# A change to a kernel

A Trainium2 kernel in Tile for eight cores. Each change is traced through the code before it is run; then its result is given, and at the end why.

## The inputs

From the reference program:

~~~python
kernel_name = 'mk_conv_attn_hybrid_d2_conv_nchw256_r2_8e67aa'
~~~

The reference program's inputs, by name, type and shape, before any split over the cores:

~~~text
x: bfloat16 [2, 128, 32, 32]
L0_conv_gn_weight: bfloat16 [128]
L0_conv_gn_bias: bfloat16 [128]
L0_conv_qkv_weight: bfloat16 [384, 128]
L0_conv_out_weight: bfloat16 [128, 128]
L0_conv_out_bias: bfloat16 [128]
L1_attn_Wk: bfloat16 [128, 128]
L1_attn_bk: bfloat16 [128]
L1_attn_Wq: bfloat16 [128, 128]
L1_attn_bq: bfloat16 [128]
L1_attn_Wv: bfloat16 [128, 128]
L1_attn_bv: bfloat16 [128]
L1_attn_Wr: bfloat16 [128, 128]
L1_attn_br: bfloat16 [128]
L1_ffn_Wr: bfloat16 [128, 8]
L1_ffn_br: bfloat16 [8]
L1_ffn_ln_g: bfloat16 [8, 128]
L1_ffn_ln_b: bfloat16 [8, 128]
L1_ffn_W1: bfloat16 [8, 128, 512]
L1_ffn_b1: bfloat16 [8, 512]
L1_ffn_W2: bfloat16 [8, 512, 128]
L1_ffn_b2: bfloat16 [8, 128]
~~~

## The kernel

This version passes the check below.

~~~python
import math
import ml_dtypes
import numpy as np
import concourse.bass as bass
from concourse import mybir
AF = mybir.ActivationFunctionType
ALU = mybir.AluOpType
AX = mybir.AxisListType
BF = mybir.dt.bfloat16
F32 = mybir.dt.float32
I32 = mybir.dt.int32
RG = [list(range(8))]
EPS = 1e-5
SAFE = 1e30
HALF_BITS = int(np.float32(0.5).view(np.int32))
def input_shard_spec():
    return {}
def kernel(tc, ins, outs):
    nc = tc.nc
    out = outs[0]
    PE, ACT, DVE, POOL, SP = (mybir.EngineType.PE, mybir.EngineType.Activation, mybir.EngineType.DVE,
                              mybir.EngineType.Pool, mybir.EngineType.SP)
    eye = np.eye(128, dtype=np.float32)
    hmask = np.kron(np.eye(8), np.ones((16, 16))).astype(np.float32)
    one0 = np.zeros((128, 128), np.float32)
    one0[0, :] = 1.0
    cb = np.concatenate([eye, np.ones((128, 128), np.float32), one0, hmask], axis=1)
    cbf_d = nc.inline_tensor(cb.astype(ml_dtypes.bfloat16), name="cbf")
    gmask = np.kron(np.eye(16), np.full((8, 8), 1.0 / 8192)).astype(np.float32)
    hm4 = np.kron(np.eye(4), np.ones((32, 1))).astype(np.float32)
    cfm = np.concatenate([gmask, hm4, hm4 / math.sqrt(128.0), np.full((128, 2), -0.5, np.float32), np.full((128, 1), EPS, np.float32),
                          np.full((128, 5), 1.0, np.float32)], axis=1)
    cf_d = nc.inline_tensor(cfm, name="cf32")
    with (
        tc.sbuf_pool(name="const", bufs=1) as cp,
        tc.sbuf_pool(name="work", bufs=2) as wp,
        tc.psum_pool(name="psT", bufs=4) as psT,
        tc.psum_pool(name="psM", bufs=4) as psM,
        tc.manual_schedule(engines={PE, ACT, DVE, POOL}),
    ):
        def mm_tile(shape, dt=F32):
            return psM.tile(shape, dt, name="mm", tag="mm")
        def bank(shape):
            return psT.tile(shape, F32, name="t", tag="t")
        def nosync(a, b):
            tc.add_manual_dep(a.ins, b.ins.name,
                              mybir.DependencyInfo(mybir.DependencyClass.NoSync, mybir.DependencyReason.DATA),
                              reason="engine order")
        x_sb = [cp.tile([128, 1024], BF, name=f"x{b}") for b in range(2)]
        xv = ins["x"][:].rearrange("b c h w -> b c (h w)")
        cbf = cp.tile([128, 512], BF, name="cbf_sb")
        qkvw = cp.tile([32, 4, 3, 128], BF, name="qkvw")
        rows = cp.tile([32, 128], BF, name="rows")
        rows2 = cp.tile([32, 128], BF, name="rows2")
        row0 = cp.tile([128, 2, 128], BF, name="row0")
        cf = cp.tile([128, 144], F32, name="cf_sb")
        wsm = cp.tile([128, 5, 128], BF, name="wsm")
        w1_sb = cp.tile([128, 8, 512], BF, name="w1_sb")
        w2_sb = cp.tile([128, 8, 512], BF, name="w2_sb")
        xo = cp.tile([128, 2, 128], BF, name="xo")
        b1_sb = cp.tile([128, 512], BF, name="b1_sb")
        wr_sb = cp.tile([128, 8], BF, name="wr_sb")
        fbr = cp.tile([128, 8], BF, name="fbr")
        b2_sb = cp.tile([8, 128], BF, name="b2_sb")
        ez = [cp.tile([128, 4, 2, 48], BF, name=f"ez{b}") for b in range(2)]
        va = [cp.tile([128, 8, 17], BF, name=f"va{b}") for b in range(2)]
        identf = cp.tile([128, 128], F32, name="identf")
        wrf = cp.tile([128, 8], F32, name="wrf")
        V = [cp.tile([128, 8, 4, 33], BF, name=f"v{b}") for b in range(2)]
        ident, onesb, one0b = cbf[:, 0:128], cbf[:, 128:256], cbf[:, 256:384]
        hmask3 = cbf[:, 384:512].rearrange("p (h v) -> p h v", h=8)
        gmaskf, mhalf, epst = cf[:, 0:128], cf[:, 136:138], cf[:, 138:139]
        onesf = cf[:, 139:140]
        nc.sync.dma_start(out=x_sb[0][:], in_=xv[0])
        nc.scalar.dma_start(out=cbf[:, 0:128], in_=cbf_d[:, 0:128])
        nc.scalar.dma_start(out=qkvw[:], in_=ins["L0_conv_qkv_weight"][:].rearrange("(n t d) c -> d n t c", n=4, t=3))
        nc.scalar.preload_act_table_set("natural_log_exp_and_others")
        zz = cp.tile([128, 640], BF, name="zz")
        nc.vector.memset(zz[:], 0.0)
        def spin(n):
            w = bank([128, 512])
            for _ in range(n):
                nc.tensor.matmul(w[:], lhsT=zz[:, 0:128], rhs=zz[:, 128:640], start=True, stop=True)
        nc.vector.memset(rows[:], 0.0)
        nc.vector.memset(rows2[:], 0.0)
        nc.vector.memset(row0[:], 0.0)
        nc.vector.memset(b1_sb[:], 0.0)
        nc.sync.dma_start(out=cf[:], in_=cf_d[:])
        for i, n in enumerate(["L0_conv_gn_weight", "L0_conv_gn_bias"]):
            nc.sync.dma_start(out=rows[i : i + 1, :], in_=ins[n][:].unsqueeze(0))
        nc.sync.dma_start(out=x_sb[1][:], in_=xv[1])
        nc.sync.dma_start(out=cbf[:, 128:512], in_=cbf_d[:, 128:512])
        for i, n in enumerate(["L0_conv_out_weight", "L1_attn_Wk", "L1_attn_Wq", "L1_attn_Wv", "L1_attn_Wr"]):
            nc.sync.dma_start(out=wsm[:, i, :], in_=ins[n][:])
        nc.sync.dma_start(out=rows2[8:16, :], in_=ins["L1_ffn_ln_g"][:])
        nc.sync.dma_start(out=rows2[16:24, :], in_=ins["L1_ffn_ln_b"][:])
        nc.sync.dma_start(out=wr_sb[:], in_=ins["L1_ffn_Wr"][:])
        nc.sync.dma_start(out=fbr[:], in_=ins["L1_ffn_br"][:].unsqueeze(0).broadcast_to([128, 8]))
        nc.sync.dma_start(out=b2_sb[:], in_=ins["L1_ffn_b2"][:])
        nc.sync.dma_start(out=b1_sb[0:8, :], in_=ins["L1_ffn_b1"][:])
        for hf in range(2):
            nc.sync.dma_start(out=w1_sb[:, 4 * hf : 4 * hf + 4, :],
                              in_=ins["L1_ffn_W1"][4 * hf : 4 * hf + 4].rearrange("e d h -> d e h"))
        for hf in range(2):
            nc.sync.dma_start(out=w2_sb[:, 4 * hf : 4 * hf + 4, :].rearrange("p e (hc d) -> p e hc d", hc=4),
                              in_=ins["L1_ffn_W2"][4 * hf : 4 * hf + 4].rearrange("e (p hc) d -> p e hc d", hc=4))
        pid = nc.gpsimd.partition_id()
        for i, n in enumerate(["L1_attn_br", "L1_attn_bv"]):
            nc.gpsimd.dma_start(out=rows2[i : i + 1, :], in_=ins[n][:].unsqueeze(0))
        nc.gpsimd.dma_start(out=row0[0:1, 0, :], in_=ins["L0_conv_out_bias"][:].unsqueeze(0))
        nc.gpsimd.dma_start(out=row0[0:1, 1, :], in_=ins["L1_attn_bq"][:].unsqueeze(0))
        def own(b):
            nc.gpsimd.tensor_copy(
                out=xo[:, b, :].unsqueeze(2),
                in_=x_sb[b][:].rearrange("p (d j) -> p d j", j=8)[:, :, bass.ds(pid, 1)])
        own(0)
        def pool_fill():
            own(1)
            for b in range(2):
                nc.gpsimd.memset(V[b][:, :, :, 32:33], 1.0)
            nc.gpsimd.tensor_copy(out=identf[:], in_=ident)
        def pool_fill2():
            for b in range(2):
                nc.gpsimd.memset(ez[b][:], 0.0)
                nc.gpsimd.memset(va[b][:, :, 16:17], 1.0)
        def pool_late():
            nc.gpsimd.tensor_copy(out=wrf[:], in_=wr_sb[:])
        G = cp.tile([128, 4, 128], BF, name="G")
        wvT = cp.tile([128, 128], BF, name="wvT")
        cols = cp.tile([128, 32], F32, name="cols")
        gbb = cp.tile([128, 1], BF, name="gbb")
        beta = cp.tile([128, 5], F32, name="beta")
        INV = 1.0 / math.sqrt(128.0)
        def s_w1():
            pt = mm_tile([128, 32], BF)
            nc.tensor.transpose(pt[:], rows[:], ident[0:32, 0:32])
            nc.vector.tensor_copy(out=cols[:], in_=pt[:])
            yield
            pgm = mm_tile([128, 4, 128])
            for h in range(4):
                nc.tensor.matmul(pgm[:, h, :], lhsT=qkvw[:, h, 0, :], rhs=qkvw[:, h, 1, :], start=True, stop=True)
            pt = mm_tile([128, 4, 32], BF)
            for h in range(4):
                nc.tensor.transpose(pt[:, h, :], qkvw[:, h, 2, :], ident[0:32, 0:32])
            nc.scalar.activation(out=G[:], in_=pgm[:], func=AF.Copy, scale=INV)
            pv = pt
            nc.vector.tensor_copy(out=gbb[:], in_=cols[:, 1:2])
            nc.vector.tensor_copy(out=wvT[:], in_=pv[:].rearrange("c h d -> c (h d)"))
            yield
            pt = mm_tile([128, 5])
            nc.tensor.matmul(pt[:, 0:1], lhsT=wvT[:], rhs=gbb[:], start=True, stop=True)
            for h in range(4):
                nc.tensor.matmul(pt[:, 1 + h : 2 + h], lhsT=G[:, h, :], rhs=gbb[:], start=True, stop=True)
            yield
            nc.vector.tensor_copy(out=beta[:], in_=pt[:])
            yield
        QK, XN, ON, T1, PKQ, ALLP, QT, R2, P1 = ([None, None] for _ in range(9))
        PAY = [cp.tile([128, 18], F32, name=f"pay{b}") for b in range(2)]
        T1J = cp.tile([128, 2, 128], F32, name="t1j")
        bad = cp.tile([128, 2], F32, name="bad")
        zr = [cp.tile([128, 4], F32, name=f"zr{b}") for b in range(2)]
        PT = [cp.tile([128, 8, 4, 128], BF, name=f"pT{b}") for b in range(2)]
        JUNK = cp.tile([128, 2, 1024], BF, name="junk")
        def s_gn(b):
            mv = wp.tile([128, 2], F32, name="gmv")
            gs = wp.tile([128, 6], F32, name="gs")
            nc.scalar.activation(out=JUNK[:, 0, :], in_=x_sb[b][:], func=AF.Square, accum_out=mv[:, 1:2])
            if b == 1:
                yield
            nc.vector.tensor_scalar(out=JUNK[:, 1, :], in0=x_sb[b][:], scalar1=1.0, scalar2=0.0, op0=ALU.mult, op1=ALU.add,
                                    accum_out=mv[:, 0:1])
            yield
            pg = mm_tile([128, 2])
            nc.tensor.matmul(pg[:], lhsT=gmaskf, rhs=mv[:], start=True, stop=True)
            yield
            nc.vector.tensor_copy(out=gs[:, 0:2], in_=pg[:])
            nc.vector.scalar_tensor_tensor(out=gs[:, 2:3], in0=gs[:, 0:1], scalar=gs[:, 0:1], in1=gs[:, 1:2],
                                           op0=ALU.mult, op1=ALU.subtract)
            xno = wp.tile([128, 128], BF, name="xno")
            xn = wp.tile([128, 1024], BF, name="xn")
            qk = wp.tile([128, 4, 128], BF, name="qk")
            QK[b], XN[b] = qk, xn
            half = [(xn[:, 512 * i : 512 * i + 512], x_sb[b][:, 512 * i : 512 * i + 512]) for i in range(2)]
            if b == 0:
                nc.scalar.activation(out=gs[:, 3:4], in_=gs[:, 2:3], func=AF.Ln, scale=-1.0, bias=epst)
                nc.scalar.activation(out=gs[:, 3:4], in_=gs[:, 3:4], func=AF.Exp, scale=-0.5)
            else:
                nc.gpsimd.tensor_scalar(out=gs[:, 3:4], in0=gs[:, 2:3], scalar1=-1.0, scalar2=EPS, op0=ALU.mult, op1=ALU.add)
                nc.gpsimd.tensor_tensor(out=gs[:, 3:4], in0=gs[:, 3:4], in1=mhalf[:, 0:1], op=ALU.pow)
            yield
            nc.vector.tensor_scalar(out=gs[:, 3:4], in0=gs[:, 3:4], scalar1=cols[:, 0:1], scalar2=None, op0=ALU.mult)
            nc.vector.tensor_scalar(out=xno[:], in0=xo[:, b, :], scalar1=gs[:, 0:1], scalar2=gs[:, 3:4], op0=ALU.subtract, op1=ALU.mult)
            nc.vector.tensor_scalar(out=half[0][0], in0=half[0][1], scalar1=gs[:, 0:1], scalar2=gs[:, 3:4],
                                    op0=ALU.subtract, op1=ALU.mult)
            yield
            ps = [mm_tile([128, 1, 128]), mm_tile([128, 3, 128])]
            for h in range(4):
                nc.tensor.matmul(ps[min(h, 1)][:, max(h - 1, 0), :], lhsT=G[:, h, :], rhs=xno[:], start=True, stop=True)
            for i in range(2):
                if b == 0 and i == 0:
                    nc.scalar.activation(out=qk[:, 0, :], in_=ps[0][:, 0, :], func=AF.Identity, bias=beta[:, 1:2])
                elif i == 0:
                    nc.vector.tensor_scalar(out=qk[:, 0, :], in0=ps[0][:, 0, :], scalar1=beta[:, 1:2], scalar2=None, op0=ALU.add)
                else:
                    nc.vector.tensor_tensor(out=qk[:, 1:4, :], in0=ps[1][:],
                                            in1=beta[:, 2:5].unsqueeze(2).broadcast_to([128, 3, 128]), op=ALU.add)
            yield
            nc.vector.tensor_scalar(out=half[1][0], in0=half[1][1], scalar1=gs[:, 0:1], scalar2=gs[:, 3:4],
                                    op0=ALU.subtract, op1=ALU.mult)
            yield
        def s_v(b):
            xn, v = XN[b], V[b]
            for i in range(2):
                pv = mm_tile([128, 4, 128])
                for t in range(4):
                    kt = 4 * i + t
                    nc.tensor.matmul(pv[:, t, :], lhsT=xn[:, 128 * kt : 128 * kt + 128], rhs=wvT[:],
                                     start=True, stop=True)
                yield
                nc.vector.tensor_copy(out=v[:, 4 * i : 4 * i + 4, :, 0:32], in_=pv[:].rearrange("p t (h d) -> p t h d", h=4))
                yield
        def s_t(b):
            xn, qk = XN[b], QK[b]
            for kt in range(8):
                t = bank([128, 4, 128])
                nc.tensor.matmul(t[:], lhsT=xn[:, 128 * kt : 128 * kt + 128], rhs=qk[:], start=True, stop=True)
                nc.scalar.activation(out=PT[b][:, kt, :, :], in_=t[:], func=AF.Exp)
                yield
        def pv_mm(po, pt_sb, v, kts):
            for kt in kts:
                for h in range(4):
                    nc.tensor.matmul(po[:, h, :], lhsT=pt_sb[:, kt, h, :], rhs=v[:, kt, h, :],
                                     start=(kt == 0 and h == 0), stop=(kt == 7 and h == 3))
        def normalise(po, on):
            rc = wp.tile([128, 4], F32, name="rc")
            nc.vector.reciprocal(rc[:].unsqueeze(2), po[:, :, 32:33])
            nc.vector.tensor_tensor(out=on[:], in0=po[:, :, 0:32], in1=rc[:].unsqueeze(2).broadcast_to([128, 4, 32]), op=ALU.mult)
            return rc
        def s_pv(b):
            po = mm_tile([128, 4, 33])
            for i in range(2):
                pv_mm(po, PT[b], V[b], range(4 * i, 4 * i + 4))
                yield
            on = wp.tile([128, 4, 32], BF, name="on")
            rc = normalise(po, on)
            ON[b] = on
            yield
            nc.vector.tensor_tensor(out=zr[b][:].unsqueeze(2), in0=po[:, :, 32:33], in1=rc[:].unsqueeze(2), op=ALU.max)
            nc.vector.tensor_reduce(out=PAY[b][:, 17:18], in_=zr[b][:], axis=AX.X, op=ALU.max)
            yield
        def attn_safe(b, on, sx):
            xn, v, qk = XN[b], V[b], QK[b]
            mpad = wp.tile([128, 4, 32], F32, name="mpad", bufs=1)
            nc.vector.memset(mpad[:], 0.0)
            mh = wp.tile([128, 4, 2], F32, name="mh", bufs=1)
            for h in range(4):
                for i in range(2):
                    nc.tensor.matmul(sx[:], lhsT=qk[:, h, :], rhs=xn[:, 512 * i : 512 * i + 512],
                                     start=True, stop=True)
                    nc.vector.tensor_reduce(out=mh[:, h, i : i + 1], in_=sx[:], axis=AX.X, op=ALU.max, negate=True)
            nc.vector.tensor_tensor(out=mpad[:, :, 0:1], in0=mh[:, :, 0:1], in1=mh[:, :, 1:2], op=ALU.min)
            nc.tensor.transpose(sx[:, 0:128], mpad[:].rearrange("p h i -> p (h i)"), identf[:])
            mT = wp.tile([128, 128], BF, name="mT", bufs=1)
            nc.vector.tensor_copy(out=mT[:], in_=sx[:, 0:128])
            pt_sb = wp.tile([128, 8, 4, 128], BF, name="pT2", bufs=1)
            t = sx[:].rearrange("p (j q) -> p j q", j=4)
            for h in range(4):
                for i in range(2):
                    nc.tensor.matmul(t, lhsT=onesb[32 * h : 32 * h + 1, :],
                                     rhs=mT[32 * h : 32 * h + 1, :].unsqueeze(1).broadcast_to([1, 4, 128]),
                                     start=True, stop=False)
                    for j in range(4):
                        kt = 4 * i + j
                        nc.tensor.matmul(t[:, j, :], lhsT=xn[:, 128 * kt : 128 * kt + 128], rhs=qk[:, h, :], start=False, stop=(j == 3))
                    nc.scalar.activation(out=pt_sb[:, 4 * i : 4 * i + 4, h, :], in_=t, func=AF.Exp)
            po = sx[:, 0:132].rearrange("p (h d) -> p h d", h=4)
            pv_mm(po, pt_sb, v, range(8))
            normalise(po, on)
        wsmT = cp.tile([128, 5, 128], BF, name="wsmT")
        cols2 = cp.tile([128, 32], F32, name="cols2")
        bvb = cp.tile([128, 1], BF, name="bvb")
        dconst = cp.tile([128, 1], F32, name="dconst")
        gd = cp.tile([128, 8], F32, name="gd")
        M = cp.tile([128, 8, 128], BF, name="M")
        wt = cp.tile([128, 8, 512], BF, name="wt")
        woT, wkT, wrT = wsmT[:, 0, :], wsmT[:, 1, :], wsmT[:, 4, :]
        wqvT = wsmT[:, 2:4, :]
        def s_w2():
            pt = mm_tile([128, 5, 128], BF)
            for t in range(5):
                nc.tensor.transpose(pt[:, t, :], wsm[:, t, :], ident)
            yield
            nc.vector.tensor_copy(out=wsmT[:], in_=pt[:])
            yield
            pt = mm_tile([128, 32], BF)
            nc.tensor.transpose(pt[:], rows2[:], ident[0:32, 0:32])
            nc.vector.tensor_copy(out=cols2[:], in_=pt[:])
            nc.vector.tensor_copy(out=bvb[:], in_=cols2[:, 1:2])
            nc.gpsimd.tensor_tensor(out=gd[:], in0=cols2[:, 16:24], in1=cols2[:, 8:16], op=ALU.subtract)
            nc.gpsimd.tensor_scalar(out=gd[:], in0=gd[:], scalar1=1.0 / 128, scalar2=1.0, op0=ALU.mult, op1=ALU.mult)
            yield
            pt = mm_tile([128, 1])
            nc.tensor.matmul(pt[:], lhsT=wrT, rhs=bvb[:], start=True, stop=True)
            nc.vector.tensor_add(out=dconst[:], in0=pt[:], in1=cols2[:, 0:1])
            yield
        def s_m():
            nc.gpsimd.tensor_scalar(out=b1_sb[0:8, :], in0=b1_sb[0:8, :], scalar1=1.0 / 128, scalar2=1.0, op0=ALU.mult, op1=ALU.mult)
            for e in range(8):
                nc.gpsimd.tensor_scalar(out=M[:, e, :], in0=ident, scalar1=cols2[:, 8 + e : 9 + e], scalar2=gd[:, e : e + 1],
                                        op0=ALU.mult, op1=ALU.add)
                yield
        def s_wf():
            for e in range(8):
                pw = bank([128, 512])
                nc.tensor.matmul(pw[:], lhsT=ident[:, e : e + 1].broadcast_to([128, 128]), rhs=b1_sb[:], start=True, stop=False)
                yield
                nc.tensor.matmul(pw[:], lhsT=M[:, e, :], rhs=w1_sb[:, e, :], start=False, stop=True)
                yield
                nc.scalar.activation(out=wt[:, e, :], in_=pw[:], func=AF.Copy)
                yield
        def s_chain(b, safe=False):
            pot = mm_tile([128, 128], BF)
            nc.tensor.transpose(pot[:], ON[b][:].rearrange("p h d -> p (h d)"), ident)
            p1 = mm_tile([128, 128])
            nc.tensor.matmul(p1[:], lhsT=xo[:, b, :], rhs=ident, start=True, stop=False)
            nc.tensor.matmul(p1[:], lhsT=one0b, rhs=row0[:, 0, :], start=False, stop=False)
            oT = wp.tile([128, 128], BF, name="oT")
            nc.vector.tensor_scalar(out=oT[:], in0=pot[:], scalar1=beta[:, 0:1], scalar2=None, op0=ALU.add)
            yield
            nc.tensor.matmul(p1[:], lhsT=oT[:], rhs=woT, start=False, stop=True)
            st = wp.tile([128, 6], F32, name="st1")
            nc.vector.bn_stats(st[:], p1[:])
            mv = wp.tile([128, 2], F32, name="mv1")
            nc.vector.bn_aggr(mv[:], st[:])
            rs = wp.tile([128, 1], F32, name="rs1")
            t1 = wp.tile([128, 128], F32, name="t1")[:] if safe else T1J[:, b, :]
            T1[b], P1[b] = t1, p1
            if b == 1:
                nc.scalar.activation(out=rs[:], in_=mv[:, 1:2], func=AF.Ln, bias=epst)
                nc.scalar.activation(out=rs[:], in_=rs[:], func=AF.Exp, scale=-0.5)
            else:
                nc.vector.tensor_scalar(out=rs[:], in0=mv[:, 1:2], scalar1=EPS, scalar2=None, op0=ALU.add)
                nc.gpsimd.tensor_tensor(out=rs[:], in0=rs[:], in1=mhalf[:, 0:1], op=ALU.pow)
            yield
            tn = wp.tile([128, 128], BF, name="tn")
            nc.vector.tensor_scalar(out=tn[:], in0=p1[:], scalar1=mv[:, 0:1], scalar2=rs[:, 0:1], op0=ALU.subtract, op1=ALU.mult)
            pay = wp.tile([128, 18], F32, name="pay")[:] if safe else PAY[b][:]
            yield
            pk = mm_tile([128, 128])
            nc.tensor.matmul(pk[:], lhsT=tn[:], rhs=wkT, start=True, stop=not safe)
            pqv = mm_tile([128, 2, 128])
            nc.tensor.matmul(pqv[:], lhsT=tn[:], rhs=wqvT, start=True, stop=False)
            nc.tensor.matmul(pqv[:, 0, :], lhsT=one0b, rhs=row0[:, 1, :], start=False, stop=True)
            PKQ[b] = pqv
            if safe:
                pkT = mm_tile([128, 128])
                nc.tensor.matmul(pkT[:], lhsT=wkT, rhs=tn[:], start=True, stop=True)
                nm = wp.tile([128, 1], BF, name="nm")
                nc.vector.tensor_reduce(out=nm[:], in_=pkT[:], axis=AX.X, op=ALU.max, negate=True)
                dg = wp.tile([128, 128], BF, name="dg")
                nc.vector.tensor_scalar(out=dg[:], in0=ident, scalar1=nm[:, 0:1], scalar2=None, op0=ALU.mult)
                nc.tensor.matmul(pk[:], lhsT=onesb, rhs=dg[:], start=False, stop=True)
                nc.vector.tensor_copy(out=pay[:, 17:18], in_=nm[:])
            nc.scalar.activation(out=ez[b][:, :, :, 0:16], in_=pk[:].rearrange("p (q s i) -> p q s i", q=4, s=2), func=AF.Exp)
            nc.scalar.activation(out=va[b][:, :, 0:16], in_=pqv[:, 1, :].rearrange("p (h v) -> p h v", h=8), func=AF.Copy)
            if safe:
                nc.scalar.activation(out=t1, in_=p1[:], func=AF.Identity, bias=dconst[:, 0:1])
            yield
            ezf = ez[b][:].rearrange("p q s i -> p (q s i)")
            pc = mm_tile([128, 17])
            for s in range(2):
                for qd in range(4):
                    nc.tensor.matmul(pc[32 * qd : 32 * qd + 32, :], lhsT=ezf[:, 96 * qd + 32 * s : 96 * qd + 32 * s + 32],
                                     rhs=va[b][:, 2 * qd + s, :], start=(s == 0), stop=(s == 1))
            nc.vector.tensor_copy(out=pay[:, 0:17], in_=pc[:])
            if safe:
                ALLP[b] = xchg(pay, [128, 8, 18])
            yield
        def s_tt(b):
            nc.scalar.activation(out=T1[b], in_=P1[b][:], func=AF.Identity, bias=dconst[:, 0:1])
            yield
        def s_xc(b):
            ALLP[b] = xchg(PAY[b][:], [128, 8, 18])
            yield
        def xchg(pay, shape):
            allp = wp.tile(shape, F32, name=f"allp{shape[2]}")
            with tc.collective(replica_groups=RG, shared_outs=[allp[:]], sems=1) as cc:
                (recv,) = cc.sems
                cc.remote_dma_broadcast_einops(allp[:], pay, remote_sem=recv, repeat="R p f -> S p R f")
                cc.wait_inc(recv, 16, acquire=[allp[:]])
            return allp
        def s_q(b):
            qm = wp.tile([128, 8], F32, name="qm")
            q3 = PKQ[b][:, 0, :].rearrange("p (h c) -> p h c", h=8)
            nc.vector.tensor_reduce(out=qm[:].unsqueeze(2), in_=q3, axis=AX.X, op=ALU.max)
            yield
            qe = wp.tile([128, 8, 16], F32, name="qe")
            nc.vector.tensor_tensor(out=qe[:], in0=q3, in1=qm[:].unsqueeze(2).broadcast_to([128, 8, 16]), op=ALU.subtract)
            nc.scalar.activation(out=qe[:], in_=qe[:], func=AF.Exp)
            yield
            qs = wp.tile([128, 8], F32, name="qs")
            nc.vector.tensor_reduce(out=qs[:].unsqueeze(2), in_=qe[:], axis=AX.X, op=ALU.add)
            yield
            nc.vector.reciprocal(qs[:], qs[:])
            yield
            qn = wp.tile([128, 8, 16], BF, name="qn")
            nc.vector.tensor_tensor(out=qn[:], in0=qe[:], in1=qs[:].unsqueeze(2).broadcast_to([128, 8, 16]), op=ALU.mult)
            yield
            pqt = mm_tile([128, 128], BF)
            nc.tensor.transpose(pqt[:], qn[:].rearrange("p h c -> p (h c)"), ident)
            qT = wp.tile([128, 128], BF, name="qT")
            nc.scalar.activation(out=qT[:], in_=pqt[:], func=AF.Copy)
            QT[b] = qT
            yield
        def s_b(b):
            allp, t1 = ALLP[b], T1[b]
            cs = wp.tile([128, 18], F32, name="cs")
            nM = wp.tile([128, 1], F32, name="nM")
            nc.vector.tensor_reduce(out=nM[:], in_=allp[:, :, 17], axis=AX.X, op=ALU.min)
            w = wp.tile([128, 8], F32, name="w")
            nc.vector.tensor_scalar(out=w[:], in0=allp[:, :, 17], scalar1=-1.0, scalar2=nM[:, 0:1], op0=ALU.mult, op1=ALU.add)
            nc.scalar.activation(out=w[:], in_=w[:], func=AF.Exp)
            cw = wp.tile([128, 8, 17], F32, name="cw")
            nc.vector.tensor_tensor(out=cw[:], in0=allp[:, :, 0:17], in1=w[:].unsqueeze(2).broadcast_to([128, 8, 17]), op=ALU.mult)
            nc.vector.tensor_reduce(out=cs[:, 0:17].unsqueeze(2), in_=cw[:].rearrange("p s v -> p v s"), axis=AX.X, op=ALU.add)
            rz = wp.tile([128, 1], F32, name="rz")
            nc.vector.reciprocal(rz[:], cs[:, 16:17])
            cblk = wp.tile([128, 8, 16], BF, name="cblk")
            nc.vector.scalar_tensor_tensor(out=cblk[:], in0=cs[:, 0:16].unsqueeze(1).broadcast_to([128, 8, 16]), scalar=rz[:, 0:1],
                                           in1=hmask3, op0=ALU.mult, op1=ALU.mult)
            pa = mm_tile([128, 128])
            nc.tensor.matmul(pa[:], lhsT=cblk[:].rearrange("p h v -> p (h v)"), rhs=QT[b][:], start=True, stop=True)
            a_sb = wp.tile([128, 128], BF, name="a_sb")
            nc.vector.tensor_copy(out=a_sb[:], in_=pa[:])
            po2 = mm_tile([128, 128])
            nc.tensor.matmul(po2[:], lhsT=wrT, rhs=a_sb[:], start=True, stop=True)
            t2 = wp.tile([128, 128], F32, name="t2")
            nc.vector.tensor_add(out=t2[:], in0=po2[:], in1=t1)
            st = wp.tile([128, 6], F32, name="st2")
            nc.vector.bn_stats(st[:], t2[:])
            mv = wp.tile([128, 2], F32, name="mv2")
            nc.vector.bn_aggr(mv[:], st[:])
            ve = wp.tile([128, 2], F32, name="ve2")
            nc.vector.tensor_scalar(out=ve[:, 0:1], in0=mv[:, 1:2], scalar1=1.0 + EPS, scalar2=EPS * EPS, op0=ALU.mult, op1=ALU.add)
            nc.vector.tensor_scalar(out=ve[:, 1:2], in0=mv[:, 1:2], scalar1=1.0, scalar2=EPS, op0=ALU.mult, op1=ALU.add)
            sc = wp.tile([128, 2], F32, name="sc2")
            nc.gpsimd.tensor_tensor(out=sc[:, 0:1], in0=ve[:, 0:1], in1=mhalf[:, 0:1], op=ALU.pow)
            nc.gpsimd.tensor_tensor(out=sc[:, 1:2], in0=ve[:, 1:2], in1=mhalf[:, 0:1], op=ALU.pow)
            xf = wp.tile([128, 128], BF, name="xf")
            nc.vector.tensor_scalar(out=xf[:], in0=t2[:], scalar1=mv[:, 0:1], scalar2=sc[:, 0:1], op0=ALU.subtract, op1=ALU.mult)
            pxt = mm_tile([128, 128], BF)
            nc.tensor.transpose(pxt[:], xf[:], ident)
            u = wp.tile([128, 128], F32, name="u")
            nc.vector.tensor_scalar(out=u[:], in0=t2[:], scalar1=mv[:, 0:1], scalar2=sc[:, 1:2], op0=ALU.subtract, op1=ALU.mult)
            xT = wp.tile([128, 128], BF, name="xT")
            nc.vector.tensor_scalar(out=xT[:], in0=pxt[:], scalar1=1.0, scalar2=None, op0=ALU.add)
            R2[b] = [t2[:], u[:], xT[:], None, None]
            yield
        def s_mg(b):
            cs = wp.tile([128, 18], F32, name=f"csj{b}")
            nc.vector.tensor_reduce(out=cs[:].unsqueeze(2), in_=ALLP[b][:].rearrange("p s v -> p v s"), axis=AX.X, op=ALU.add)
            yield
            rz = wp.tile([128, 1], F32, name=f"rzj{b}")
            nc.vector.reciprocal(rz[:], cs[:, 16:17])
            yield
            cblk = wp.tile([128, 8, 16], BF, name="cblk")
            nc.vector.scalar_tensor_tensor(out=cblk[:], in0=cs[:, 0:16].unsqueeze(1).broadcast_to([128, 8, 16]), scalar=rz[:, 0:1],
                                           in1=hmask3, op0=ALU.mult, op1=ALU.mult)
            nc.gpsimd.tensor_tensor(out=bad[:, b : b + 1], in0=cs[:, 16:17], in1=rz[:], op=ALU.add)
            nc.gpsimd.tensor_tensor(out=bad[:, b : b + 1], in0=bad[:, b : b + 1], in1=cs[:, 17:18], op=ALU.add)
            yield
            pa = mm_tile([128, 128])
            asb = wp.tile([128, 128], BF, name=f"asb{b}")
            nc.tensor.matmul(pa[:], lhsT=cblk[:].rearrange("p h v -> p (h v)"), rhs=QT[b][:], start=True, stop=True)
            if b == 0:
                nc.scalar.activation(out=asb[:], in_=pa[:], func=AF.Copy)
            else:
                nc.vector.tensor_copy(out=asb[:], in_=pa[:])
            yield
            po2 = mm_tile([128, 128])
            nc.tensor.matmul(po2[:], lhsT=wrT, rhs=asb[:], start=True, stop=True)
            t2 = wp.tile([128, 128], F32, name=f"t2j{b}")
            R2[b] = [t2[:], None, None, None, None]
            nc.vector.tensor_add(out=t2[:], in0=po2[:], in1=T1J[:, b, :])
            yield
            st = wp.tile([128, 6], F32, name=f"st2j{b}")
            nc.vector.bn_stats(st[:], t2[:])
            yield
            mv = wp.tile([128, 2], F32, name=f"mv2j{b}")
            nc.vector.bn_aggr(mv[:], st[:])
            yield
            ve, vu, sc, su = (wp.tile([128, 1], F32, name=f"{n}{b}") for n in ("ve", "vu", "sc", "su"))
            nc.vector.tensor_scalar(out=ve[:], in0=mv[:, 1:2], scalar1=1.0 + EPS, scalar2=EPS * EPS, op0=ALU.mult, op1=ALU.add)
            nc.gpsimd.tensor_tensor(out=sc[:], in0=ve[:], in1=mhalf[:, 0:1], op=ALU.pow)
            nc.vector.tensor_scalar(out=vu[:], in0=mv[:, 1:2], scalar1=1.0, scalar2=EPS, op0=ALU.mult, op1=ALU.add)
            nc.gpsimd.tensor_tensor(out=su[:], in0=vu[:], in1=mhalf[:, 0:1], op=ALU.pow)
            SU[b] = su
            yield
            xf = wp.tile([128, 128], BF, name="xf")
            nc.vector.tensor_scalar(out=xf[:], in0=t2[:], scalar1=mv[:, 0:1], scalar2=sc[:, 0:1], op0=ALU.subtract, op1=ALU.mult)
            pxt = mm_tile([128, 128], BF)
            nc.tensor.transpose(pxt[:], xf[:], ident)
            yield
            xT = wp.tile([128, 128], BF, name="xT")
            nc.vector.tensor_scalar(out=xT[:], in0=pxt[:], scalar1=1.0, scalar2=None, op0=ALU.add)
            R2[b][2] = xT[:]
            yield
        SU = [None, None]
        wrc = cp.tile([128, 8], F32, name="wrc")
        def s_wc():
            ps = mm_tile([128, 8])
            nc.tensor.matmul(ps[:], lhsT=onesb, rhs=wr_sb[:], start=True, stop=True)
            nc.vector.scalar_tensor_tensor(out=wrc[:], in0=ps[:], scalar=-1.0 / 128, in1=wr_sb[:], op0=ALU.mult, op1=ALU.add)
            yield
        def s_rt(b):
            put = mm_tile([128, 128])
            nc.tensor.transpose(put[:], R2[b][0], identf[:])
            yield
            uT = wp.tile([128, 128], F32, name="uT")
            nc.scalar.activation(out=uT[:], in_=put[:], func=AF.Copy)
            yield
            pl = mm_tile([128, 8])
            nc.tensor.matmul(pl[:], lhsT=uT[:], rhs=wrc[:], start=True, stop=True)
            yield
            L, top, nb, mk, th = (wp.tile([128, n], F32, name=f"rj{i}") for i, n in enumerate((8, 8, 1, 8, 8)))
            nc.vector.scalar_tensor_tensor(out=L[:], in0=pl[:], scalar=SU[b][:, 0:1], in1=fbr[:], op0=ALU.mult, op1=ALU.add)
            yield
            nc.vector.max(top[:], L[:])
            yield
            nc.vector.tensor_scalar(out=nb[:], in0=top[:, 0:1], scalar1=top[:, 1:2], scalar2=-0.5, op0=ALU.add, op1=ALU.mult)
            nc.vector.tensor_scalar(out=mk[:], in0=L[:], scalar1=top[:, 1:2], scalar2=0.5, op0=ALU.is_ge, op1=ALU.mult)
            nc.scalar.activation(out=th[:], in_=L[:], func=AF.Tanh, bias=nb[:, 0:1])
            yield
            g = wp.tile([128, 8], F32, name="gj")
            nc.vector.scalar_tensor_tensor(out=g[:], in0=th[:], scalar=1.0, in1=mk[:], op0=ALU.add, op1=ALU.mult)
            R2[b][3] = g
            gT = wp.tile([8, 128], BF, name="gTj")
            pgt = mm_tile([8, 128])
            nc.tensor.transpose(pgt[:], g[:], identf[:])
            nc.vector.tensor_copy(out=gT[:], in_=pgt[:])
            yield
            pb = mm_tile([128, 128])
            nc.tensor.matmul(pb[:], lhsT=gT[:], rhs=b2_sb[:], start=True, stop=True)
            acc = wp.tile([128, 128], F32, name="acc")
            nc.vector.tensor_add(out=acc[:], in0=pb[:], in1=R2[b][0])
            R2[b][4] = acc
            yield
        def s_r(b):
            t2, u = R2[b][:2]
            put = mm_tile([128, 128])
            nc.tensor.transpose(put[:], u, identf[:])
            uT = wp.tile([128, 128], F32, name="uT")
            nc.vector.tensor_copy(out=uT[:], in_=put[:])
            yield
            pl = mm_tile([128, 8])
            nc.tensor.matmul(pl[:], lhsT=uT[:], rhs=wrf[:], start=True, stop=True)
            L = wp.tile([128, 8], F32, name="L")
            nc.vector.tensor_add(out=L[:], in0=pl[:], in1=fbr[:])
            top = wp.tile([128, 8], F32, name="top")
            nc.vector.max(top[:], L[:])
            nb = wp.tile([128, 1], F32, name="nb")
            nc.vector.tensor_scalar(out=nb[:], in0=top[:, 0:1], scalar1=top[:, 1:2], scalar2=-0.5, op0=ALU.add, op1=ALU.mult)
            mk = wp.tile([128, 8], F32, name="mk")
            nc.vector.tensor_scalar(out=mk[:], in0=L[:], scalar1=top[:, 1:2], scalar2=0.5, op0=ALU.is_ge, op1=ALU.mult)
            th = wp.tile([128, 8], F32, name="th")
            nc.scalar.activation(out=th[:], in_=L[:], func=AF.Tanh, bias=nb[:, 0:1])
            yield
            g = wp.tile([128, 8], F32, name="g")
            nc.vector.scalar_tensor_tensor(out=g[:], in0=th[:], scalar=1.0, in1=mk[:], op0=ALU.add, op1=ALU.mult)
            R2[b][3] = g
            pgt = mm_tile([8, 128])
            nc.tensor.transpose(pgt[:], g[:], identf[:])
            gT = wp.tile([8, 128], BF, name="gT")
            nc.vector.tensor_copy(out=gT[:], in_=pgt[:])
            yield
            pb = mm_tile([128, 128])
            nc.tensor.matmul(pb[:], lhsT=gT[:], rhs=b2_sb[:], start=True, stop=True)
            acc = wp.tile([128, 128], F32, name="acc")
            nc.vector.tensor_add(out=acc[:], in0=pb[:], in1=t2)
            R2[b][4] = acc
            yield
        HB = {}
        def s_up(b):
            xT = R2[b][2]
            for e in range(8):
                ph = bank([128, 4, 128])
                for hc in range(4):
                    nc.tensor.matmul(ph[:, hc, :], lhsT=wt[:, e, :].rearrange("c (p hc) -> c hc p", hc=4)[:, hc, :], rhs=xT,
                                     start=True, stop=True)
                hb = wp.tile([128, 4, 128], BF, name="hb", bufs=16)
                nc.scalar.activation(out=hb[:], in_=ph[:], func=AF.Gelu)
                HB[b, e] = hb
                yield
        OB = [None, None]
        def s_dn(b):
            py = {}
            for i in range(8 + LEAD[b]):
                if i < 8:
                    py[i] = mm_tile([128, 128])
                    for hc in range(4):
                        nc.tensor.matmul(py[i][:], lhsT=HB[b, i][:, hc, :], rhs=w2_sb[:, i, 128 * hc : 128 * hc + 128],
                                         start=(hc == 0), stop=(hc == 3))
                e = i - LEAD[b]
                if e < 0:
                    yield
                    continue
                g, acc = R2[b][3:5]
                if e == 1:
                    odd = wp.tile([128, 128], F32, name="odd")
                    nc.vector.tensor_scalar(out=odd[:], in0=py[e][:], scalar1=g[:, e : e + 1], scalar2=None, op0=ALU.mult)
                    yield
                    continue
                src = odd if e % 2 else acc
                dst = src
                if e >= 6:
                    dst = wp.tile([128, 128], BF, name=f"ob{e}")
                    OB[b] = (OB[b], dst) if e == 7 else dst
                nc.vector.scalar_tensor_tensor(out=dst[:], in0=py[e][:], scalar=g[:, e : e + 1], in1=src[:], op0=ALU.mult, op1=ALU.add)
                yield
        LEAD = [2, 0]
        def s_out(b):
            pf = mm_tile([128, 128])
            for i in range(2):
                nc.tensor.matmul(pf[:], lhsT=OB[b][i][:], rhs=ident, start=(i == 0), stop=(i == 1))
            fin = wp.tile([128, 128], BF, name="fin")
            nc.vector.tensor_copy(out=fin[:], in_=pf[:])
            allx = wp.tile([128, 8, 128], BF, name="allx")
            with tc.collective(replica_groups=RG, shared_outs=[allx[:]], sems=1) as cc:
                (recv,) = cc.sems
                cc.remote_dma_broadcast_einops(allx[:], fin[:], remote_sem=recv, repeat="R p f -> S p R f")
                cc.wait_inc(recv, 16, acquire=[allx[:]])
            yield
            fo = wp.tile([128, 128, 8], BF, name="fo")
            od = out[b].rearrange("c h w -> c (h w)")
            cut = 64 if b == 0 else 80
            for i, (lo, hi) in enumerate(((0, cut), (cut, 128))):
                o, a = fo[:, lo:hi, :].rearrange("p d j -> p j d"), allx[:, :, lo:hi]
                if i == 0 or b == 0:
                    nc.vector.tensor_copy(out=o, in_=a)
                else:
                    nc.scalar.activation(out=o, in_=a, func=AF.Copy)
                (nc.scalar if b and i else nc.sync).dma_start(out=od[:, 8 * lo : 8 * hi], in_=fo[:, lo:hi, :].rearrange("p d j -> p (d j)"))
            yield
        def s_flag():
            pf = mm_tile([1, 2])
            nc.tensor.matmul(pf[:], lhsT=onesf, rhs=bad[:], start=True, stop=True)
            fs = cp.tile([1, 2], F32, name="fs")
            nc.vector.tensor_copy(out=fs[:], in_=pf[:])
            fl = cp.tile([1, 1], F32, name="fl")
            nc.vector.tensor_scalar(out=fl[:], in0=fs[:, 0:1], scalar1=fs[:, 1:2], scalar2=SAFE, op0=ALU.add, op1=ALU.is_le)
            FLAG.append(fl)
            yield
            FLAG.append(nc.values_load(FLAG[0][:].bitcast(I32)))
            yield
        FLAG = []
        def s_safe():
            with tc.If(FLAG[1] < HALF_BITS):
                for b in range(2):
                    on = wp.tile([128, 4, 32], BF, name="on")
                    sx = mm_tile([128, 512])
                    attn_safe(b, on, sx)
                    ON[b] = on
                    for stage in (s_chain(b, True), s_q(b), s_b(b), s_r(b)):
                        for _ in stage:
                            pass
                    up, dn = s_up(b), s_dn(b)
                    for _ in range(8):
                        next(up), next(dn)
                    for _ in s_out(b):
                        pass
            yield
        live = {}
        def go(*names):
            for n in names:
                n, _, c = n.partition("*")
                if n not in live:
                    f, a = n.rstrip("01"), n[len(n.rstrip("01")):]
                    live[n] = globals_[f](int(a)) if a else globals_[f]()
                for _ in range(int(c or 1)):
                    next(live[n], None)
        globals_ = dict(gn=s_gn, w=s_w1, v=s_v, fl=s_flag, safe=s_safe, t=s_t, pv=s_pv, ww=s_w2, wf=s_wf, m=s_m, ch=s_chain, q=s_q, mg=s_mg, xc=s_xc, tt=s_tt, rt=s_rt, wc=s_wc,
                        r=s_r, up=s_up, dn=s_dn, out=s_out)
        spin(8)
        go("gn0*3")
        pool_fill()
        go("w*2", "gn1")
        spin(3)
        go("w", "gn0", "w", "gn0", "v0", "t0*2", "gn1*2", "t0*2", "gn0", "gn1")
        pool_fill2()
        go("v0*2", "ww", "t0", "t0", "gn1", "t0*2", "gn1", "ww", "pv0", "v0", "t1", "gn1", "ww", "t1", "v1", "m*4", "t1")
        go("pv0", "t1", "v1", "v1", "pv0*2", "t1", "ch0", "t1", "ww", "ch0", "v1", "m*4", "t1", "ch0", "t1", "pv1", "tt0", "wf*3", "pv1", "ch0", "pv1", "wf*3")
        pool_late()
        go("q0", "ch1", "pv1", "q0", "ch0", "xc0", "wf*2", "ch1", "wf", "wf*2")
        spin(1)
        go("q0", "q0", "wf", "ch1*2", "q0", "mg0", "q0", "wf*2", "mg0*2", "ch1", "xc1", "mg0", "wf", "q1*2", "tt1", "mg0", "wc")
        nc.scalar.preload_act_table_set("gelu_and_others")
        go("rt0", "wf*2", "mg0", "q1", "mg0", "q1", "mg0", "mg1", "q1", "mg1")
        spin(2)
        go("q1", "rt0", "mg0", "mg1", "mg0", "rt0", "up0", "wf", "mg1", "rt0", "up0", "rt0", "wf*2", "up0", "rt0", "mg1", "up0", "wf", "mg1", "rt0", "up0", "mg1", "mg1", "rt0", "wf*2", "dn0", "rt1*2", "up0", "wf", "dn0", "mg1", "up0", "mg1", "dn0", "up0", "dn0", "rt1", "up1", "dn0", "rt1", "dn0", "rt1", "up1", "rt1", "dn0", "up1", "dn0", "rt1", "dn0", "up1", "rt1")
        go("dn0", "up1", "dn1", "up1", "dn1", "up1", "out0", "dn1", "up1", "dn1*5")
        go("out1", "fl", "out0", "fl", "out1", "safe")
        assert all(next(g, None) is None for g in live.values())
~~~

## The check

Each version is built for the chip and then run in the instruction-level simulator with its race detector on. The run must end, and the outputs must be finite and agree with the reference within bounds. A version can fail by a data race, a semaphore race, a deadlock, NaN or inf, wrong values, a read of memory that it has not written, or a refusal by the build. The simulator fills memory that was never written with NaN and refuses most reads of bytes that still belong to an earlier tile. Tile gives a tile its slot at its first write; tiles of one tag take their slots in the order in which the code first writes them, while other ready work may be reordered; a deadlock over slots is found when the kernel is built.

## Change 1, to the kernel above

~~~diff
--- before.py
+++ after.py
@@ -34,8 +34,8 @@
     with (
         tc.sbuf_pool(name="const", bufs=1) as cp,
         tc.sbuf_pool(name="work", bufs=2) as wp,
-        tc.psum_pool(name="psT", bufs=4) as psT,
-        tc.psum_pool(name="psM", bufs=4) as psM,
+        tc.psum_pool(name="psT", bufs=3) as psT,
+        tc.psum_pool(name="psM", bufs=5) as psM,
         tc.manual_schedule(engines={PE, ACT, DVE, POOL}),
     ):
         def mm_tile(shape, dt=F32):
@@ -688,15 +688,15 @@
         go("w", "gn0", "w", "gn0", "v0", "t0*2", "gn1*2", "t0*2", "gn0", "gn1")
         pool_fill2()
         go("v0*2", "ww", "t0", "t0", "gn1", "t0*2", "gn1", "ww", "pv0", "v0", "t1", "gn1", "ww", "t1", "v1", "m*4", "t1")
-        go("pv0", "t1", "v1", "v1", "pv0*2", "t1", "ch0", "t1", "ww", "ch0", "v1", "m*4", "t1", "ch0", "t1", "pv1", "tt0", "wf*3", "pv1", "ch0", "pv1", "wf*3")
+        go("pv0", "t1", "v1", "v1", "pv0*2", "t1", "ch0", "t1", "ww", "ch0", "v1", "m*4", "t1", "ch0", "t1", "pv1", "wf*3", "pv1", "ch0", "pv1")
         pool_late()
-        go("q0", "ch1", "pv1", "q0", "ch0", "xc0", "wf*2", "ch1", "wf", "wf*2")
+        go("q0", "ch1", "ch0", "xc0", "tt0", "wf*2", "ch1", "q0", "wf", "pv1", "wf*2")
         spin(1)
-        go("q0", "q0", "wf", "ch1*2", "q0", "mg0", "q0", "wf*2", "mg0*2", "ch1", "xc1", "mg0", "wf", "q1*2", "tt1", "mg0", "wc")
+        go("q0", "wf", "ch1*2", "q0*2", "mg0", "q0", "wf*2", "mg0*2", "ch1", "xc1", "mg0", "wf", "q1*2", "tt1", "mg0", "wc")
         nc.scalar.preload_act_table_set("gelu_and_others")
-        go("rt0", "wf*2", "mg0", "q1", "mg0", "q1", "mg0", "mg1", "q1", "mg1")
+        go("rt0", "wf*2", "mg0", "q1", "mg0", "q1", "mg0", "q1", "mg1", "mg1")
         spin(2)
-        go("q1", "rt0", "mg0", "mg1", "mg0", "rt0", "up0", "wf", "mg1", "rt0", "up0", "rt0", "wf*2", "up0", "rt0", "mg1", "up0", "wf", "mg1", "rt0", "up0", "mg1", "mg1", "rt0", "wf*2", "dn0", "rt1*2", "up0", "wf", "dn0", "mg1", "up0", "mg1", "dn0", "up0", "dn0", "rt1", "up1", "dn0", "rt1", "dn0", "rt1", "up1", "rt1", "dn0", "up1", "dn0", "rt1", "dn0", "up1", "rt1")
+        go("q1", "rt0", "mg0*2", "rt0", "up0", "mg1", "up0", "mg1", "wf", "rt0*2", "up0", "mg1", "wf*2", "rt0", "up0", "mg1", "wf", "mg1", "rt0", "up0", "mg1", "rt0", "rt1*2", "wf*2", "dn0", "mg1", "up0", "wf", "dn0", "mg1", "up0", "dn0", "up0", "dn0", "rt1", "up1", "dn0", "rt1", "dn0", "rt1", "up1", "rt1", "dn0", "up1", "dn0", "rt1", "dn0", "up1", "rt1")
         go("dn0", "up1", "dn1", "up1", "dn1", "up1", "out0", "dn1", "up1", "dn1*5")
         go("out1", "fl", "out0", "fl", "out1", "safe")
         assert all(next(g, None) is None for g in live.values())
~~~

### Trace

1. The diff, hunk by hunk.
 - `psT` goes from 4 to 3 slots (tag `t`: `spin`, `s_t`, `s_wf`, `s_up`). `psM` goes from 4 to 5 (tag `mm`). The total stays 8 one-bank slots.
 - First changed `go`: `tt0` and the second `wf*3` are gone.
 - After `pool_late()`: `ch0`, `xc0`, `tt0` come earlier, `q0` moves, and `pv1` comes later.
 - After `spin(1)`: one `q0` leaves the front and `q0*2` stands later.
 - After the gelu preload: `q1` and `mg1` swap.
 - The long line after `spin(2)`: `mg0`, `mg1`, `rt0`, `up0` and `wf` are interleaved anew.

2. PSUM space. Every `mm` and `t` tile fits one 2 KiB bank; the largest are [128,512] F32. 3 + 5 = 8 banks, and the Trainium skill gives 8 banks per partition. This fits exactly.

3. Is any Python state read while still None? `ch1` stage 1 reads `ON[1]`, which is set by the third `pv1`. That call ends the first changed line, so `ON[1]` is ready. `tt0` reads `T1[0]` and `P1[0]`, set in `ch0` stage 2, earlier. `xc0` follows `ch0` stage 5, which writes `pay[:, 0:17]`; `pay[:, 17:18]` comes from the fourth `pv0`. `mg0` stage 1 follows `xc0`. `mg0` stage 4 needs `QT[0]` from the sixth `q0` (2 calls, then 1, 2, 1), which precedes it. `mg1` stage 4 follows `q1` stage 6, the first call after `spin(2)`. No None is read here.

4. Does moving `tt0` behind `ch1` exhaust `psM`? At `ch1` stage 1 the live tiles are `p1` of batch 0 (until `tt0`), `po` of batch 1 (until the fourth `pv1`) and `pqv` of batch 0 (until `q0` stage 2). `pot` and `p1` of batch 1 make five. `pot` is finished by the `oT` read in the same stage, so `pc` of `ch0` stage 5 can take its slot. Then `tt0`, `q0` and `pv1` free three more. `tt0` is an ACT instruction that needs only `P1[0]` and `dconst`, both already issued, so even a wait on its slot closes no cycle.

5. Later `psM` use. `ch1` stage 4 adds `pk` and `pqv` beside `p1`; `pk` is read in its own stage. In the long line `put`, `pl` and `pxt` overlap one or two at a time. `dn0` holds `py[0]`, `py[1]`, `py[2]` until stage 3 reads `py[0]`; `pxt` of `mg1` stage 9 is read by stage 10, before `py[2]`. That is three live at most there, and no fifth-slot cycle appears.

6. `psT` with three slots. `s_wf` keeps `pw` open over three stages, while `s_t`, `s_up` and `spin` end their use in their own call. The longest open interval follows the gelu preload: one `pw` is open, then `spin(2)`, `up0` and `up0` write three banks before `wf` closes it. Could the third of these be made to wait for `pw`? The spin bank has no reader and is free once its two matmuls are done; slots come from a free pool, so the second `up0` can use the spin slot. A strictly rotating assignment would hang here, because the closing ACT copy lies behind the second Gelu. With a free pool it does not.

7. Are the `wf` stages still complete? `s_wf` has 8 × 3 = 24 stages. Passing code: 3 + 3 in the first line, 2 + 1 + 2 after `pool_late`, 1 + 2 + 1 after `spin(1)`, 2 after the preload, 1 + 2 + 1 + 2 + 1 in the long line. The sum is 6 + 5 + 4 + 2 + 7 = 24. Changed code: 3, then 2 + 1 + 2 = 5 (8), then 1 + 2 + 1 = 4 (12), then 2 (14), then `wf`, `wf*2`, `wf`, `wf*2`, `wf` = 7 (21). The sum is 21; the dropped `wf*3` is replaced nowhere.

8. What 21 stages write. Stages 3e+1 to 3e+3 serve expert e, and the last is `nc.scalar.activation(out=wt[:, e, :], in_=pw[:], func=AF.Copy)`. Stage 21 writes `wt[:, 6, :]`. Expert 7 would be stages 22 to 24. The final `next(g, None)` in the assert runs only stage 22, one matmul, and that comes after everything else. The assert itself cannot catch this, since a `yield` also gives None.

9. Who reads `wt[:, 7, :]`? `up0` in the long line: the first two calls are e = 0, 1 (wf at 14, experts 0 to 3 written); the third is e = 2 with wf at 15; the fourth e = 3 with wf at 17; the fifth e = 4 with wf at 18, which includes expert 4. The sixth is e = 5 with wf at 20, and expert 5 was written at stage 18. The seventh is e = 6 with wf at 21, written. The eighth, after the third `dn0`, is e = 7: `lhsT=wt[:, e, :].rearrange(...)` reads `wt[:, 7, :]`. No instruction writes those bytes: `wt` is a `bufs=1` tile of `const`, has no memset, and its only writer is `s_wf`.

10. Does something else cover it? `JUNK` and the other const tiles have their own slots. `up1` reads the same columns again. Memory never written holds NaN in the simulator, so if the read were let through, the `ph` bank, Gelu, `hb`, `py` and the outputs would become NaN on every core.

11. Other counts: `rt0` 1+1+1+2+1+1+1 = 8; `mg0` 1+2+1+1 up to stage 5, three more after the preload, then two = 10; `mg1` 2 + 8 = 10; `pv1` 3 + 1 = 4; `ch0` and `ch1` 5 each. Only `wf` falls short.

12. Weighing. The slot changes appear to close under free-pool allocation; a build deadlock on `psT` remains a lesser possibility. The read of `wt[:, 7, :]`, which nothing writes, is certain on every schedule. The forecast is a read of never-written memory at the eighth `up0`, with NaN as its consequence.

Verdict before the run: it reads memory that it has not written, or goes out of bounds (chance of passing: 3 in 100).

### Result

The version read memory that it had not written, or went out of bounds.

~~~text
concourse.bass_interp.WorkerFailure: Worker process crashed during simulation: 1 (exit code 1), 2 (exit code 1), 3 (exit code 1), 4 (exit code 1), 5 (exit code 1), 6 (exit code 1), 7 (exit code 1), 8 (exit code 1)
Worker 1 raised RuntimeError: Attempt to read data for sbuf tensor wt_189 (id: 51) accessed memory that's uninitialized
(The other workers' errors are in this exception's `raised`, and on stderr.)
~~~

## Trying a fix

Steps 7 to 9 found it: 21 of the 24 `wf` stages run, so `wt_189`, which is `wt`, lacks expert 7 when the eighth `up0` reads it. Restoring the dropped `wf*3` before `pool_late()` supplies them and keeps each later open `pw` interval in place.

~~~diff
--- before.py
+++ after.py
@@ -689,5 +689,5 @@
         pool_fill2()
         go("v0*2", "ww", "t0", "t0", "gn1", "t0*2", "gn1", "ww", "pv0", "v0", "t1", "gn1", "ww", "t1", "v1", "m*4", "t1")
-        go("pv0", "t1", "v1", "v1", "pv0*2", "t1", "ch0", "t1", "ww", "ch0", "v1", "m*4", "t1", "ch0", "t1", "pv1", "wf*3", "pv1", "ch0", "pv1")
+        go("pv0", "t1", "v1", "v1", "pv0*2", "t1", "ch0", "t1", "ww", "ch0", "v1", "m*4", "t1", "ch0", "t1", "pv1", "wf*3", "pv1", "ch0", "pv1", "wf*3")
         pool_late()
         go("q0", "ch1", "ch0", "xc0", "tt0", "wf*2", "ch1", "q0", "wf", "pv1", "wf*2")
~~~

The counts become 6, 11, 15, 17 and 24, so the last `wf` stage writes expert 7 before the seventh `up0`. The added three stages open and close one `pw` with no other `t` tile open, and `M[:, 1, :]` is already written. The failing version was built with the same later open intervals, so a slot deadlock is unlikely. A second fault hidden behind the early stop remains the small risk. Chance of passing: 91 in 100.

The patched version passed the check.

The run ended with outputs that agree with the reference; it was not run on a chip. The patch cures the fault: 24 `wf` stages run, and expert 7 closes before the seventh `up0`. It takes back one part of the change, the removal of the second `wf*3`; the slot split and the other reordering stay. The message names no instruction, so the eighth `up0` as reader rests on the code.

## Why change 1 failed

The deciding rule comes from the message and the code: bytes that `nc.tensor.matmul` takes as `lhsT` must be written before they are read, and `wt`, with one slot and no memset, is written only by each third stage of `s_wf`. Before the change, the 6 + 5 + 4 + 2 + 7 requested stages covered all eight experts. A chip would be harmed (not run): expert 7's up-projection would use whatever bytes SBUF held, and its product, scaled by expert 7's gate in `s_dn`, reaches `out`.

The trace in hindsight. The forecast was right. One remark of step 1 is false: it lists `tt0` among the calls that come earlier after `pool_late()`, while `tt0` leaves the first changed line and comes later than before, as step 4 has it; nothing in the forecast rests on it. Steps 7 to 9 decided it, and their counts hold. Step 8 also saw why the assert stays silent.

The runs settle the doubt of step 6: the failing version was built and its simulation started, and the patched version ran to its end, so the 3 + 5 slot split gives no deadlock in either order. Step 6 leaned on free-pool slots, which the printed lines do not show.

To carry over. When a hand-written order of generator calls is rearranged, recount each generator's requested stages against its yields, and check the last element written against its reader; an assert that `next(g, None)` is None does not detect a generator that stops early at a bare `yield`.
